# A change to a kernel

A Trainium2 kernel in raw Bass. Each change is traced through the code before it is run; then its result is given, and at the end why.

## The inputs

From the reference program:

~~~python
kernel_name = 'mk_flamingo_gated_d4_seqx_r8_d158c9'
~~~

The reference program's inputs, by name, type and shape:

~~~text
x: float32 [32, 64, 128]
ctx_1024: float32 [32, 64, 128]
mask_BxSxS2_bf0: bool [32, 64, 64]
mask_BxS2_bf1: bool [32, 64]
g_xattn: float32 [4]
g_ffn: float32 [4]
L0_ffn_gate_w: float32 [16, 128]
L0_ffn_w_gate_up: float32 [16, 128, 128]
L0_ffn_w_down: float32 [16, 64, 128]
L0_ffn_shared_w_gate: float32 [352, 128]
L0_ffn_shared_w_up: float32 [352, 128]
L0_ffn_shared_w_down: float32 [128, 352]
L0_ffn_shared_gate_w: float32 [1, 128]
L1_xattn_wq: float32 [128, 128]
L1_xattn_bq: float32 [128]
L1_xattn_wk: float32 [128, 128]
L1_xattn_bk: float32 [128]
L1_xattn_wv: float32 [128, 128]
L1_xattn_bv: float32 [128]
L1_xattn_wo: float32 [128, 128]
L1_xattn_bo: float32 [128]
L1_ffn_Wr: float32 [128, 8]
L1_ffn_br: float32 [8]
L1_ffn_W1: float32 [8, 128, 512]
L1_ffn_b1: float32 [8, 512]
L1_ffn_g1: float32 [8, 512]
L1_ffn_be1: float32 [8, 512]
L1_ffn_W2: float32 [8, 512, 128]
L1_ffn_b2: float32 [8, 128]
L1_ffn_g2: float32 [8, 128]
L1_ffn_be2: float32 [8, 128]
L2_xattn_W_Q: float32 [128, 128]
L2_xattn_W_K: float32 [128, 128]
L2_xattn_W_V: float32 [128, 128]
L2_xattn_W_O: float32 [128, 128]
L2_ffn_Wg: float32 [4, 128]
L2_ffn_bg: float32 [4]
L2_ffn_Wi: float32 [512, 128]
L2_ffn_Wo: float32 [128, 512]
L2_ffn_A: float32 [4, 4, 128]
L2_ffn_B: float32 [4, 512, 4]
L3_xattn_ln_x_g: float32 [128]
L3_xattn_ln_x_b: float32 [128]
L3_xattn_ln_l_g: float32 [128]
L3_xattn_ln_l_b: float32 [128]
L3_xattn_qn_g: float32 [64]
L3_xattn_kn_g: float32 [64]
L3_xattn_Wq: float32 [128, 1024]
L3_xattn_Wkv: float32 [128, 2048]
L3_xattn_Wout: float32 [1024, 128]
L3_xattn_bout: float32 [128]
L3_ffn_qw: float32 [128, 128]
L3_ffn_qb: float32 [128]
L3_ffn_kw: float32 [128, 32]
L3_ffn_kb: float32 [32]
L3_ffn_vw: float32 [128, 32]
L3_ffn_vb: float32 [32]
L3_ffn_ow: float32 [128, 128]
L3_ffn_ob: float32 [128]
L3_ffn_gate_w: float32 [128, 8]
L3_ffn_w1: float32 [8, 128, 256]
L3_ffn_w2: float32 [8, 256, 128]
L3_ffn_norm1_w: float32 [128]
L3_ffn_norm2_w: float32 [128]
~~~

## The kernel

This version passes the check below. Parts that the changes do not touch are left out, as marked.

~~~python
from contextlib import ExitStack
import concourse.bass as bass
from concourse import mybir
F32 = mybir.dt.float32
I32 = mybir.dt.int32
U32 = mybir.dt.uint32
U8 = mybir.dt.uint8
ALU = mybir.AluOpType
ACT = mybir.ActivationFunctionType
AX = mybir.AxisListType.X
P = 128
BATCH, SEQ, D = 32, 64, 128
TILES = 4
TOK = TILES * P
PAIR = P // SEQ
BLOCKS = BATCH * SEQ // TOK
# ... lines 17 to 28 left out
L3X = dict(lxg=1, lxb=1, llg=1, llb=1, qn=1, kn=1, bout=D, wq=1024, wkv=2048, wout=8 * D)
# ... lines 30 to 41 left out
        self.engine, self.sem, self.n = None, sem, n
    def on(self, engine):
        self.engine = engine
# ... lines 45 to 69 left out
        self.bank0, self.all_used = bank0, all_used
# ... lines 71 to 89 left out
def build(nc, args, out):
    ctx = ExitStack()
    with ctx:
# ... lines 93 to 120 left out
        xn = sb("xn", [P, TILES, D])
        x_next = sb("x_next", [P, TILES, D])
        xn_next = sb("xn_next", [P, TILES, D])
        xnT = sb("xnT", [P, TOK])
        cxT = sb("cxT", [P, TILES * PAIR, 2, SEQ])
        mask2_words = sb("mask2", [P, TILES, SEQ // 4], I32)
        mask2 = mask2_words[:, :, :].bitcast(U8)
        mask3_words = sb("mask3", [P, TILES * PAIR, SEQ // 4], I32)
        mask3 = mask3_words[:, :, :].bitcast(U8)
        neg2 = sb("neg2", [P, TILES, SEQ])
        any2 = sb("any2", [P, TILES])
        neg3 = sb("neg3", [P, TILES * PAIR, 2, SEQ])
# ... lines 133 to 144 left out
        banks = [ctx.enter_context(nc.psum_tensor(f"bank{i}", [P, 512], F32)) for i in range(8)]
# ... lines 146 to 151 left out
        k_x3 = pieces_of(w_x3, L3X)
# ... lines 153 to 167 left out
        def due(sem, n):
            return n + now["block"] * total[sem.num]
# ... lines 170 to 182 left out
        flow = named("rows_ready:16 rows_turned:16 rowsT_ready:16 dve_steps variance_ready root_ready")
        rows_ready, rows_turned, rowsT_ready, steps_sem, variance_ready, root_ready = flow
# ... lines 185 to 226 left out
        def norm_pair(dve, link, pair):
            yield from layer_norm(dve, link, [(x, xn, t) for t in pair_tiles(pair)])
            dve.sem_inc(rows_ready, 1)
        def norm_pair_by_pool(dve, link, pair):
            yield from layer_norm(dve, link, [(x, xn, t) for t in pair_tiles(pair)], by_pool=True)
            dve.sem_inc(rows_ready, 1)
        def norm_pair_twice(dve, link, pair):
            yield from layer_norm(dve, link, [(x, xn, t) for t in pair_tiles(pair)], by_pool=True, twice=True)
            dve.sem_inc(rows_ready, 1)
        def rms_pair(dve, link, pair):
            ms = scratch()[:, 0:2]
            link.last_of([dve.scalar_tensor_tensor(norm_rows[:, t % 2, :], xn[:, t, :], 1.0, xn[:, t, :], ALU.mult,
# ... lines 239 to 244 left out
            link.last_of([dve.scalar_tensor_tensor(xn[:, t, :], xn[:, t, :], root[:, t % 2:t % 2 + 1], k_f3["n1"],
                                                   ALU.mult, ALU.mult) for t in pair_tiles(pair)])
            dve.sem_inc(rows_ready, 1)
        def rms_last(dve, link):
            rows = work[:, 8192:8704].rearrange("p (t d) -> p t d", t=TILES)
            ms = scratch()[:, 0:4]
            link.last_of([dve.scalar_tensor_tensor(rows[:, t, :], xn[:, t, :], 1.0, xn[:, t, :], ALU.mult,
# ... lines 252 to 256 left out
            link.last_of([dve.scalar_tensor_tensor(rows[:, t, :], xn[:, t, :], root[:, t:t + 1], k_f3["n2"],
# ... lines 258 to 279 left out
        def turn_pair(pe, turn, rows, pair, bank):
            pe.wait_ge(rows_ready, due(rows_ready, 2 * turn + pair - 1))
            for t in pair_tiles(pair):
                m = pe.transpose(bank[:, (t % 2) * P:(t % 2 + 1) * P], rows[:, t, :], ident)
            m.then_inc(rows_turned, 1)
        def take_pair(act, turn, pair, bank):
            act.wait_ge(rows_turned, due(rows_turned, 2 * turn + pair + 1))
            act.copy(xnT[:, pair * 2 * P:(pair + 1) * 2 * P], bank[:, 0:2 * P]).then_inc(rowsT_ready, 1)
        def take_pairs(act, turn):
            for pair in range(2):
                act.wait_ge(rows_turned, due(rows_turned, 2 * turn + pair + 1))
                act.copy(xnT[:, pair * 2 * P:(pair + 1) * 2 * P], banks[pair][:, 0:2 * P]).then_inc(rowsT_ready, 1)
# ... lines 292 to 315 left out
        class KeysValues:
# ... lines 317 to 325 left out
            def take_keys_of_pair(self, act, pair, bank):
                own = slice(2 * P * pair, 2 * P * pair + 2 * P)
                act.wait_ge(self.k_done, self.count(self.k_done, pair + 1))
                act.activation(kT[:, own], bank[:, own], ACT.Identity, bias=self.k_bias).then_inc(self.k_ready, 1)
            def values(self, pe, half, bank):
                for b in range(4):
                    at = (4 * half + b) * SEQ
                    for h2 in range(2):
                        m = pe.matmul(bank[64 * h2:64 * h2 + 64, b * P:(b + 1) * P], self.src[:, at:at + SEQ],
                                      self.w["wv"], start=True, stop=True)
                m.then_inc(self.v_done, 1)
            def take_keys(self, act, bank):
                act.wait_ge(self.k_done, self.count(self.k_done, 1))
                act.activation(kT, bank[:, :], ACT.Identity,
                               bias=0.0 if self.k_bias is None else self.k_bias).then_inc(self.k_ready, 1)
# ... lines 341 to 348 left out
            def key_blocks(self, engine, t):
                engine.tensor_tensor(kx[:, 2 * t:2 * t + 2, :, :],
                                     kT[:, t * P:(t + 1) * P].rearrange("p (b k) -> p b k", k=SEQ)
                                     .unsqueeze(2).to_broadcast([P, PAIR, GROUP, SEQ]),
                                     k_const["hmask"].unsqueeze(1).unsqueeze(3).to_broadcast([P, PAIR, GROUP, SEQ]),
# ... lines 354 to 358 left out
        kv3 = KeysValues(k_a3, xnT, k_a3["bk"], due, 2)
        def attention(prev, turn_no, after, w, kv, kv_waits, q_bias, neg, finish, into=None):
            here = kv_waits is None
# ... lines 362 to 369 left out
            def body(block, q_done, q_ready, scored,
                     s_ready, p_ready, turned, pT_ready, mixed, oT_ready, done, taken):
                def heads(a):
                    return a.rearrange("p (h k) -> p h k", k=SEQ)
# ... lines 374 to 376 left out
                def _(pe):
                    def scores(t):
                        if t >= 2:
                            pe.wait_ge(s_ready, due(s_ready, 2 * t - 2))
                        if neg is not None:
                            for g in range(HEADS // GROUP):
                                pe.matmul(banks[2 * (t % 2) + g][:, :], ident,
                                          neg[:, t, :].unsqueeze(1).to_broadcast([P, GROUP, SEQ]), start=True, stop=False)
# ... lines 385 to 387 left out
                        for b in range(PAIR):
                            for g in range(HEADS // GROUP):
                                r = slice(64 * g, 64 * g + 64)
                                m = pe.matmul(banks[2 * (t % 2) + g][64 * b:64 * b + 64, :],
                                              qT[r, (2 * t + b) * SEQ:(2 * t + b + 1) * SEQ],
                                              kx[r, 2 * t + b, :, :], start=(neg is None), stop=True)
                        m.then_inc(scored, 1)
                    def turn(t):
                        if t == 0:
                            pe.wait_ge(q_ready, due(q_ready, 2))
                        if t == 0 and here:
                            pe.wait_ge(kv.k_ready, due(kv.k_ready, 2))
                        for half in range(2):
                            pe.wait_ge(p_ready, due(p_ready, 2 * t + half + 1))
                            if t >= 1:
                                pe.wait_ge(pT_ready, due(pT_ready, 2 * t + half - 1))
                            for c in range(4 * half, 4 * half + 4):
                                m = pe.transpose(banks[4 + half][:, (c % 4) * P:(c % 4 + 1) * P],
                                                 p_sb[t % 2][:, c * P:(c + 1) * P], ident)
                            m.then_inc(turned, 1)
                    def mix(t):
                        pe.wait_ge(pT_ready, due(pT_ready, 2 * t + 2))
                        if here:
# ... lines 411 to 415 left out
                        for b in range(PAIR):
                            for i in range(2):
                                for c in range(HP // 2):
                                    at = (2 * c + i) * P + b * SEQ
                                    pe.matmul(o_bank(t)[32 * c:32 * c + 32, b * SEQ:(b + 1) * SEQ],
                                              v_blocks[:, t, b, c, i, :], pT[t % 2][:, at:at + SEQ],
                                              start=(i == 0), stop=(i == 1))
                        for i in range(2):
                            for c in range(HP // 2):
                                at = (2 * c + i) * P
                                m = pe.matmul(o_bank(t)[32 * c:32 * c + 32, P:2 * P], row_sum[:, i, :],
                                              pT[t % 2][:, at:at + P], start=(i == 0), stop=(i == 1))
                        m.then_inc(mixed, 1)
                    def project(t):
                        pe.wait_ge(oT_ready, due(oT_ready, t + 1))
                        pe.matmul(o_bank(t)[:, 2 * P:2 * P + D], oT[t % 2], w["wo"],
                                  start=True, stop=True).then_inc(done, 1)
                    def queries(pair):
                        own = slice(2 * P * pair, 2 * P * pair + 2 * P)
                        pe.wait_ge(rowsT_ready, due(rowsT_ready, 2 * turn_no + pair + 1))
                        pe.matmul(banks[4][:, own], w["wq"], xnT[:, own], start=True, stop=True).then_inc(q_done, 1)
                    if not here:
                        for signal in kv_waits:
# ... lines 439 to 445 stand in the diff
                    if here:
                        kv.keys_of_pair(pe, 0, banks[5])
                        wait_for(pe, prev.all_used)
                        kv.values(pe, 0, banks[6])
                    scores(0)
                    wait_for(pe, prev.all_used)
                    turn_pair(pe, turn_no, xn, 1, banks[7])
                    queries(1)
                    if here:
                        kv.keys_of_pair(pe, 1, banks[5])
                        kv.values(pe, 1, banks[7])
                    for step in range(TILES + 3):
                        if step == 4:
                            mix(2)
                        if 0 <= step - 1 < TILES:
                            turn(step - 1)
                        if 0 <= step - 2 < TILES and step != 4:
                            mix(step - 2)
                        if 0 <= step - 3 < TILES:
                            project(step - 3)
                        if step + 1 < TILES:
                            scores(step + 1)
                @block.gpsimd
                def _(pool):
                    for pair in range(2):
                        give_root(pool, 2)
                @block.scalar
# ... lines 473 to 479 stand in the diff
                        if here:
                            kv.take_keys_of_pair(act, pair, banks[5])
                    def exps(t):
                        for half in range(2):
                            act.wait_ge(s_ready, due(s_ready, 2 * t + half + 1))
                            own = slice(512 * half, 512 * half + 512)
                            act.activation(p_sb[t % 2][:, own], s_sb[t % 2][:, own], ACT.Exp).then_inc(p_ready, 1)
                    def take_pT(t):
                        if t >= 2:
                            act.wait_ge(mixed, due(mixed, t - 1))
                        for half in range(2):
                            act.wait_ge(turned, due(turned, 2 * t + half + 1))
                            act.copy(pT[t % 2][:, 512 * half:512 * half + 512],
                                     banks[4 + half][:, :]).then_inc(pT_ready, 1)
                    for step in range(TILES + 1):
                        if 0 <= step - 1 < TILES:
                            take_pT(step - 1)
                        if step < TILES:
                            exps(step)
                @block.vector
                def _(dve):
                    link = dve_steps.on(dve)
                    if here:
# ... lines 503 to 507 left out
                    def shift(t):
                        dve.wait_ge(scored, due(scored, t + 1))
                        for half in range(2):
                            if t >= 2:
                                dve.wait_ge(turned, due(turned, 2 * (t - 2) + half + 1))
                            s = heads(banks[2 * (t % 2) + half][:, :])
                            d = heads(s_sb[t % 2][:, 512 * half:512 * half + 512])
                            hs = slice(8 * half, 8 * half + 8)
                            link(dve.tensor_reduce(mx[:, t, hs], s, AX, ALU.max))
                            ins = dve.tensor_tensor(d, s, mx[:, t, hs].unsqueeze(2).to_broadcast([P, 8, SEQ]),
# ... lines 518 to 524 left out
                    for step in range(TILES + 3):
                        if step < TILES:
                            shift(step)
                        if step == 0 and here:
# ... lines 529 to 533 left out
                        if step == 1 and into is not None:
                            rows, bias = into
                            dve.wait_ge(rows_turned, due(rows_turned, 2 * turn_no + 2))
                            link(dve.tensor_tensor(rows[:, :, :], rows[:, :, :],
                                                   bias[:, :].unsqueeze(1).to_broadcast([P, TILES, D]), ALU.add))
# ... lines 539 to 553 left out
        def add_gated(scale):
            def finish(dve, link, t, y):
                return dve.scalar_tensor_tensor(x[:, t, :], y, scale(t), x[:, t, :], ALU.mult, ALU.add)
            return finish
        def add_to_z(dve, link, t, y):
            return dve.tensor_tensor(xn[:, t, :], y, xn[:, t, :], ALU.add)
# ... lines 560 to 568 left out
        def load_block(sp, i):
# ... lines 570 to 577 left out
            sp.dma_start(mask3_words[:, :, :], m3[i:i + 1].to_broadcast([P, TILES * PAIR, SEQ // 4]))\
# ... lines 579 to 593 left out
        def context_values(pe, half):
            if half == 0:
# ... lines 596 to 598 left out
            kv1.values(pe, half, banks[2 + half])
# ... lines 600 to 605 left out
        def take_context(act):
            act.wait_ge(c_turned, ahead(c_turned, 1))
            act.copy(cT[:, :], banks[3][:, :]).then_inc(c_taken, 1)
        def take_normed_context(act):
            act.wait_ge(cn_turned, ahead(cn_turned, 1))
            act.activation(cxT[:, :, 0, :], banks[2][:, :].rearrange("p (b s) -> p b s", s=SEQ), ACT.Identity,
                           bias=k_x3["lxb"], scale=k_x3["lxg"]).then_inc(c_taken, 1)
# ... lines 613 to 652 left out
        def ffn0(i, prev, turn_no, after):
# ... lines 654 to 672 left out
            def body(block, routed, halves_ready, sig_ready, comb_ready, up_done, sil_ready, weighted, hid_ready,
# ... lines 674 to 677 left out
                def _(pe):
                    turn_pairs(pe, None, turn_no, xn_next)
# ... lines 680 to 684 left out
                    pe.wait_ge(rowsT_ready, due(rowsT_ready, 2 * turn_no + 2))
                    for t in range(TILES):
                        m = pe.matmul(banks[6][:, t * 17:(t + 1) * 17], xnT[:, t * P:(t + 1) * P], k_l0["router"],
                                      start=True, stop=True)
                    m.then_inc(routed, 1)
                    def up(s):
# ... lines 691 to 694 left out
                        xt = xnT[:, t * P:(t + 1) * P]
# ... lines 696 to 729 left out
                def _(act):
                    load_table(act, ACT.Silu)
                    take_pairs(act, turn_no)
                    act.wait_ge(halves_ready, due(halves_ready, 1))
                    act.activation(sig, halves, ACT.Tanh, scale=0.5).then_inc(sig_ready, 1)
# ... lines 735 to 740 left out
                    def take_T(s):
# ... lines 742 to 745 left out
                        act.copy(hidT[s % 2][:, 0:n], banks[4 + s % 2][:, 0:n]).then_inc(hidT_ready, 1)
# ... lines 747 to 822 left out
        def ffn1(prev, turn_no, after):
            lg = small[:, 72:104].rearrange("p (t e) -> p t e", t=TILES)
            half = small[:, 136:140].rearrange("p (t s) -> p t s", t=TILES)
# ... lines 826 to 841 left out
            def body(block, routed, half_ready, sig_ready, up_done, hT_ready, squares_summed, squared, down_done,
# ... lines 843 to 847 left out
                def _(pe):
# ... lines 849 to 851 left out
                    turn_pairs(pe, prev, turn_no, xn)
                    wait_for(pe, prev.all_used)
                    pe.wait_ge(rowsT_ready, due(rowsT_ready, 2 * turn_no + 2))
                    for t in range(TILES):
                        m = pe.matmul(banks[3][:, t * 8:(t + 1) * 8], xnT[:, t * P:(t + 1) * P], k_f1["wr"],
                                      start=True, stop=True)
                    m.then_inc(routed, 1)
                    def up(e):
                        for c in range(4):
# ... lines 861 to 865 left out
                            pe.matmul(banks[n % 3][:, :], k_f1["w1"][:, e * 512 + c * P:e * 512 + (c + 1) * P], xnT[:, :],
# ... lines 867 to 903 left out
                def _(act):
                    kv2.take_keys(act, banks[2])
                    take_pairs(act, turn_no)
                    def relus(e):
                        for c in range(4):
# ... lines 909 to 912 left out
                            act.activation(hT[e % 2][:, c, :], banks[n % 3][:, :], ACT.Relu,
                                           bias=k_f1["b1"][:, n:n + 1]).then_inc(hT_ready, 1)
# ... lines 915 to 919 left out
                    act.activation(sig, half, ACT.Tanh).then_inc(sig_ready, 1)
# ... lines 921 to 928 left out
                    for h in range(GROUP):
                        ins = act.activation(kx[:, :, h, :], kT.rearrange("p (b k) -> p b k", k=SEQ), ACT.Identity,
                                             scale=k_const["hmask"][:, h:h + 1])
                        if h == 5:
                            act.wait_ge(combT_done, due(combT_done, 1))
                            act.copy(combT, banks[0][0:16, :]).then_inc(combT_ready, 1)
# ... lines 935 to 945 left out
                def _(dve):
# ... lines 947 to 953 left out
                    link(dve.tensor_tensor(half, best[:, :, 0:1], best[:, :, 1:2], ALU.subtract))
                    dve.tensor_scalar(half, half, 0.5, None, ALU.mult).then_inc(half_ready, 1)
# ... lines 956 to 1038 left out
            stage("routed:1 half:1 sig:1 up:32 hT:32 sq_sum:8 squared:8 down:8 var1:8 root1:8 y_raw:8 var2:8 "
                  "root2:8 x_added:7 coef:1 combTd:1 combTr:1 means_done:1 means_added:1", body)
            return ends[0]
        def ffn2(prev, turn_no, after):
# ... lines 1043 to 1054 left out
            def body(block, routed, shifted, exp_ready, comb_ready, up_done, r_ready,
                     sum_ready, turned, gT_ready, down_done, taken):
                @block.tensor
                def _(pe):
                    def route(pair):
                        pe.wait_ge(rowsT_ready, due(rowsT_ready, 2 * turn_no + pair + 1))
                        for t in pair_tiles(pair):
                            m = pe.matmul(banks[6 + pair][:, t * 4:(t + 1) * 4], xnT[:, t * P:(t + 1) * P], k_f2["wg"],
                                          start=True, stop=True)
                        m.then_inc(routed, 1)
                    def up(t, experts):
                        for e in experts:
# ... lines 1067 to 1069 left out
                            pe.matmul(banks[e][:, :], xnT[:, t * P:(t + 1) * P], w_f2e[:, e, :],
# ... lines 1071 to 1088 left out
                    turn_pair(pe, turn_no, xn, 0, banks[4])
# ... lines 1090 to 1092 left out
                    turn_pair(pe, turn_no, xn, 1, banks[5])
# ... lines 1094 to 1103 left out
                def _(act):
                    def relus(t, experts):
                        for e in experts:
# ... lines 1107 to 1110 left out
                            act.activation(r[t % 2][e], banks[e][:, :], ACT.Relu, scale=weight).then_inc(r_ready, 1)
# ... lines 1112 to 1115 left out
                    def take(t):
# ... lines 1117 to 1119 left out
                        act.copy(gT[t % 2], banks[4 + t % 2][:, :]).then_inc(gT_ready, 1)
                    take_pair(act, turn_no, 0, banks[4])
                    relus(0, (0, 1))
                    take_pair(act, turn_no, 1, banks[5])
# ... lines 1124 to 1198 left out
        def perceiver(prev, turn_no, after):
# ... lines 1200 to 1216 left out
            def body(block, latents_ready, pool_link, ones_set, q_done, q_copied, q_squared, q_summed, q_normed, q_turned,
                     q_ready, k_done, k_squared, k_summed, k_rooted, k_normed, k_turned, kT_ready, v_done, v_ready, scored,
# ... lines 1219 to 1222 left out
                    return 6 if t == 1 else 4
                def head_at(c, p2):
                    return 2 * c + (p2 ^ (c // 4))
                def y_bank(t):
                    return banks[6 if t == TILES - 1 else 5]
                def o_of(j):
                    return banks[6 + j][:, 0:4 * (XD + 1)].rearrange("p (c d) -> p c d", c=4)
                @block.tensor
                def _(pe):
                    def queries(t):
                        for j in range(2):
                            if t >= 2:
                                pe.wait_ge(scores_taken, due(scores_taken, 2 * (2 * t - 4) + j + 1))
                            pe.matmul(banks[q_bank(t) + j][:, :], xnT[:, t * P:(t + 1) * P], half_of(k_x3["wq"], j),
                                      start=True, stop=True).then_inc(q_done, 1)
                    def values(b):
                        for j in range(2):
                            if b == 1:
                                pe.wait_ge(v_ready, due(v_ready, j + 1))
                            elif b >= 2:
                                pe.wait_ge(pT_ready, due(pT_ready, 2 * (b - 2) + j + 1))
# ... lines 1244 to 1249 stand in the diff
                            pe.matmul(banks[j][:, :], cxT[:, b, :, :], half_of(k_x3["wkv"], j),
                                      start=True, stop=True).then_inc(k_done, 1)
                    def turn_rows(rows, j, bank):
                        for c in range(4 * j, 4 * j + 4):
                            m = pe.transpose(bank[:, (c % 4) * P:(c % 4 + 1) * P], rows[:, c * P:(c + 1) * P], ident)
                        return m
                    def turn_keys(b):
                        for j in range(2):
                            pe.wait_ge(k_normed, due(k_normed, 2 * b + j + 1))
                            if b >= 1:
                                pe.wait_ge(scores_taken, due(scores_taken, 2 * b - 1 + j))
                            if b % 2 == 0 and b // 2 < TILES:
                                pe.wait_ge(q_ready, due(q_ready, b + j + 1))
                            if b % 2 == 1 and (b - 1) // 2 + 2 < TILES:
                                pe.wait_ge(q_copied, due(q_copied, 2 * ((b - 1) // 2 + 2) + j + 1))
                            if b in (5, 7) and j == 1:
                                pe.wait_ge(taken, due(taken, (b - 3) // 2))
                            turn_rows(k_rows, j, banks[4 + j]).then_inc(k_turned, 1)
                    def turn_queries(t):
                        for j in range(2):
                            pe.wait_ge(q_normed, due(q_normed, 2 * t + j + 1))
# ... lines 1271 to 1273 left out
                    def scores(b):
                        pe.wait_ge(kT_ready, due(kT_ready, 2 * b + 2))
                        pe.wait_ge(q_ready, due(q_ready, 2 * (b // 2) + 2))
                        for c in range(4):
                            for cc in (c, c + 4):
                                for h2 in range(2):
                                    r, p2 = slice(64 * h2, 64 * h2 + 64), h2 ^ (cc // 4)
                                    at = cc * P + (b % 2) * SEQ
                                    m = pe.matmul(banks[4 + cc // 4][64 * p2:64 * p2 + 64, c * P:(c + 1) * P],
                                                  qT[r, at:at + SEQ], kT[r, cc * P:(cc + 1) * P], start=True, stop=True)
# ... lines 1284 to 1292 left out
                    def mix(b):
                        for j in range(2):
# ... lines 1295 to 1300 left out
                                pe.wait_ge(o_ready, due(o_ready, 2 * b))
                            if j == 1 and b >= 1:
                                pe.wait_ge(oT_ready, due(oT_ready, b))
                            for c in range(4 * j, 4 * j + 4):
                                for p2 in range(2):
                                    at = c * P + 64 * p2
                                    m = pe.matmul(o_of(j)[64 * p2:64 * p2 + 64, c % 4, :], pT[:, at:at + SEQ],
                                                  v[b % 2][:, head_at(c, p2), :], start=True, stop=True)
                            m.then_inc(mixed, 1)
                    def turn_o(b):
                        pe.wait_ge(o_ready, due(o_ready, 2 * b + 2))
                        for j in range(4):
                            m = pe.transpose(banks[7][:, j * P:(j + 1) * P], o_rows[:, j * P:(j + 1) * P], ident)
                        m.then_inc(o_turned, 1)
                    def project(t, after):
                        pe.wait_ge(oT_ready, due(oT_ready, 2 * t + 2))
                        pe.wait_ge(scores_taken, due(scores_taken, 2 * after + 2))
                        if t >= 1:
                            pe.wait_ge(taken, due(taken, t))
                        for k in range(8):
                            m = pe.matmul(y_bank(t)[:, 0:D], oT[t % 2][:, k // 2, k % 2, :, :],
                                          k_x3["wout"][:, k * D:(k + 1) * D], start=(k == 0), stop=(k == 7))
                        m.then_inc(done, 1)
                    wait_for(pe, prev.bank0)
                    turn_pair(pe, turn_no, xn, 0, banks[0])
                    pe.wait_ge(rowsT_ready, due(rowsT_ready, 2 * turn_no + 1))
                    pe.wait_ge(latents_ready, due(latents_ready, 1))
                    keys(0)
                    queries(0)
                    values(0)
# ... lines 1331 to 1337 stand in the diff
                    keys(1)
                    for i in range(n + 1):
                        if i < n:
                            scores(i)
                        if i >= 1:
                            mix(i - 1)
                        if i + 1 < n:
                            values(i + 1)
                        if i % 2 == 0 and i // 2 + 2 < TILES:
                            queries(i // 2 + 2)
                        if i % 2 == 1 and (i + 1) // 2 < TILES:
# ... lines 1349 to 1354 stand in the diff
                            keys(i + 2)
                        if i + 1 < n:
                            turn_keys(i + 1)
                        if i < n:
                            turn_probs(i)
                        if i == n:
                            project(TILES - 1, n - 1)
                @block.scalar
                def _(act):
                    def take_latents(pair):
                        act.wait_ge(rows_turned, due(rows_turned, 2 * turn_no + pair + 1))
# ... lines 1366 to 1373 stand in the diff
                        for j in range(2):
                            act.wait_ge(k_done, due(k_done, 2 * b + j + 1))
                            act.activation(half_of(ksq, j), banks[j][:, :], ACT.Square).then_inc(k_squared, 1)
                    def take_queries(t):
                        if t >= 2:
                            act.wait_ge(q_turned, due(q_turned, 2 * (t - 2) + 2))
                        for j in range(2):
                            bank = banks[q_bank(t) + j][:, :]
                            act.wait_ge(q_done, due(q_done, 2 * t + j + 1))
                            if t == 0:
                                act.activation(half_of(q_sq, j), bank, ACT.Square).then_inc(q_squared, 1)
                            act.copy(half_of(q_rows[t % 2], j), bank).then_inc(q_copied, 1)
                    def square_queries(t):
                        act.wait_ge(q_copied, due(q_copied, 2 * t + 2))
                        act.wait_ge(q_summed, due(q_summed, t))
                        act.activation(q_sq, q_rows[t % 2], ACT.Square).then_inc(q_squared, 2)
                    def place_queries(t):
                        if t >= 1:
                            act.wait_ge(scored, due(scored, 2 * t))
                        for j in range(2):
                            act.wait_ge(q_turned, due(q_turned, 2 * t + j + 1))
                            act.activation(half_of(qT, j), banks[4 + j][:, :], ACT.Identity,
                                           scale=scaled[:, 4:5]).then_inc(q_ready, 1)
                    def take_keys(b):
                        if b >= 1:
                            act.wait_ge(scored, due(scored, b))
                        for j in range(2):
                            act.wait_ge(k_turned, due(k_turned, 2 * b + j + 1))
                            act.copy(half_of(kT, j), banks[4 + j][:, :]).then_inc(kT_ready, 1)
                    def exps(b):
                        act.wait_ge(mx_ready, due(mx_ready, b + 1))
                        for j in range(2):
                            for c in range(4 * j, 4 * j + 4):
                                ins = act.activation(s_sb[b % 2][:, c * P:(c + 1) * P], s_sb[b % 2][:, c * P:(c + 1) * P],
                                                     ACT.Exp, bias=negmax[b % 2][:, c:c + 1])
                            ins.then_inc(p_ready, 1)
                    def take_probs(b):
                        for j in range(2):
                            act.wait_ge(p_turned, due(p_turned, 2 * b + j + 1))
                            if b >= 1:
                                act.wait_ge(mixed, due(mixed, 2 * b - 1 + j))
                            act.copy(half_of(pT, j), banks[2 + j][:, :]).then_inc(pT_ready, 1)
                    def take_o(b):
                        act.wait_ge(o_turned, due(o_turned, b + 1))
                        if b % 2 == 0 and b >= 4:
                            act.wait_ge(done, due(done, b // 2 - 1))
                        act.copy(oT[(b // 2) % 2][:, :, :, b % 2, :],
                                 banks[7][:, :].rearrange("p (j h q) -> p j h q", j=4, h=2)).then_inc(oT_ready, 1)
                    take_latents(0)
                    square_keys(0)
                    take_queries(0)
                    take_latents(1)
                    take_queries(1)
                    place_queries(0)
                    take_keys(0)
                    square_keys(1)
                    square_queries(1)
                    for i in range(n + 1):
                        if i < n:
                            exps(i)
                        if i % 2 == 0 and i // 2 + 2 < TILES:
# ... lines 1435 to 1440 stand in the diff
                            square_keys(i + 2)
                        if i + 1 < n:
                            take_keys(i + 1)
                        if i < n:
                            take_probs(i)
                        if i in (0, 2):
                            square_queries(i // 2 + 2)
                @block.gpsimd
                def _(pool):
                    link = Chain(pool_link, due(pool_link, 0)).on(pool)
                    pool.wait_ge(rowsT_ready, due(rowsT_ready, 2 * turn_no + 2))
                    for i in range(2):
                        ins = pool.memset(v[i][:, :, XD:XD + 1], 1.0)
                    ins.then_inc(ones_set, 1)
                    link(pool.memset(half_power, -0.5))
                    def root_keys(b):
                        pool.wait_ge(k_summed, due(k_summed, b + 1))
                        if b >= 1:
                            pool.wait_ge(k_normed, due(k_normed, 2 * b))
                        pool.tensor_tensor(k_rs, k_ssq, half_power, ALU.pow).then_inc(k_rooted, 1)
                    def scale_queries(t):
                        pool.wait_ge(q_summed, due(q_summed, t + 1))
                        link(pool.tensor_tensor(q_rs, q_ssq, half_power, ALU.pow))
                        q3 = q_rows[t % 2].rearrange("p (h d) -> p h d", d=XD)
                        pool.tensor_tensor(q3, q3, q_rs.unsqueeze(2).to_broadcast([P, HEADS, XD]),
                                           ALU.mult).then_inc(q_normed, 2)
                    root_keys(0)
# ... lines 1468 to 1478 stand in the diff
                @block.vector
                def _(dve):
                    link = dve_steps.on(dve)
                    def sums(dst, sq):
                        link(dve.tensor_reduce(dst, sq.rearrange("p (h d) -> p h d", d=XD), AX, ALU.add))
                        return dve.tensor_scalar(dst, dst, 1.0 / XD, 1e-16, ALU.mult, ALU.max)
                    def sum_keys(b):
                        dve.wait_ge(k_squared, due(k_squared, 2 * b + 2))
                        return sums(k_ssq, ksq)
                    def sum_queries(t):
                        dve.wait_ge(q_squared, due(q_squared, 2 * t + 2))
                        if t >= 1:
                            dve.wait_ge(q_normed, due(q_normed, 2 * t))
                        return sums(q_ssq, q_sq)
                    def scale_half(dst, src, by):
                        return dve.tensor_tensor(dst.rearrange("p (h d) -> p h d", d=XD),
                                                 src.rearrange("p (h d) -> p h d", d=XD),
                                                 by.unsqueeze(2).to_broadcast([P, 8, XD]), ALU.mult)
                    def scale_keys(b, j):
                        if b >= 1:
                            dve.wait_ge(k_turned, due(k_turned, 2 * b - 1 + j))
                        scale_half(half_of(k_rows, j), banks[j][:, :], k_rs[:, 8 * j:8 * j + 8]).then_inc(k_normed, 1)
# ... lines 1501 to 1526 left out
                                              o_of(j)[:, :, 0:XD], rden[j].unsqueeze(2).to_broadcast([P, 4, XD]),
                                              ALU.mult).then_inc(o_ready, 1)
                    def take(t):
                        dve.wait_ge(done, due(done, t + 1))
                        dve.scalar_tensor_tensor(x[:, t, :], y_bank(t)[:, 0:D], tg[:, 3:4], x[:, t, :],
                                                 ALU.mult, ALU.add).then_inc(taken, 1)
                    sum_keys(0).then_inc(k_summed, 1)
                    link.last_of([sum_queries(0)])
                    dve.sem_inc(q_summed, 1)
                    run(rsqrt(dve, link, q_rs, q_ssq, tmp[:, 0:16]))
                    for j in range(2):
                        dve.wait_ge(q_copied, due(q_copied, 2))
                        q = half_of(q_rows[0], j)
                        scale_half(q, q, q_rs[:, 8 * j:8 * j + 8]).then_inc(q_normed, 1)
                    dve.wait_ge(k_rooted, due(k_rooted, 1))
                    for j in range(2):
                        scale_keys(0, j)
                    take_values(0)
                    for i in range(n + 1):
                        if i + 1 < n:
                            sum_keys(i + 1).then_inc(k_summed, 1)
                        if i < n:
# ... lines 1549 to 1556 stand in the diff
                            if i in (4, 6):
# ... lines 1558 to 1563 stand in the diff
                        if i in (7, 8):
                            take(i - 5)
                            dve.wait_ge(taken, due(taken, 2 * i - 12))
                            run(after(dve, link, i - 7))
                ends.append(Ends((k_normed, 16), (taken, 4)))
            stage("latents:2 plink:4 ones_set:1 q_done:8 q_copied:8 q_sq:8 q_summed:4 q_normed:8 q_turned:8 q_ready:8 "
                  "k_done:16 k_sq:16 k_summed:8 k_rooted:8 k_normed:16 k_turned:16 kT_ready:16 v_done:16 v_ready:16 "
                  "scored:8 scores_taken:16 mx_ready:8 p_ready:16 p_turned:16 pT_ready:16 mixed:16 o_ready:16 "
                  "o_turned:8 oT_ready:8 done:4 taken:4", body)
            return ends[0]
        def ffn3(i, prev, turn_no):
            probs = small[:, 72:104].rearrange("p (t e) -> p t e", t=TILES)
            tot = small[:, 136:140].rearrange("p (t s) -> p t s", t=TILES)
            wts = small[:, 140:148].rearrange("p (t s) -> p t s", t=TILES)
            comb = small[:, 256:288].rearrange("p (t e) -> p t e", t=TILES)
            chosen = small[:, 288:320].rearrange("p (t e) -> p t e", t=TILES)
            tmp = small[:, 320:352].rearrange("p (t e) -> p t e", t=TILES)
            ran = small[:, 352:392].rearrange("p (t e) -> p t e", t=TILES + 1)
            gT = [work[:, 512 * i:512 * i + 512] for i in range(16)]
            capacity = float(int(1.25 * BATCH * SEQ * 2 / 8))
            EXPERTS, LEAD, FIRST = 8, 3, 4
            more = i + 1 < BLOCKS
            ends = []
            def body(block, routed, tanh_done, chosen_ready, ranked, up_done, g_ready, down_done, added):
# ... lines 1588 to 1590 left out
                def _(pe):
                    def half_ups(pair):
                        own = slice(2 * P * pair, 2 * P * pair + 2 * P)
                        for n in range(FIRST):
                            m = pe.matmul(banks[n][:, own], k_f3["w1"][:, n * P:(n + 1) * P], xnT[:, own],
# ... lines 1596 to 1598 left out
                    turn_pair(pe, turn_no, xn, 0, banks[4])
                    pe.wait_ge(rowsT_ready, due(rowsT_ready, 2 * turn_no + 1))
                    wait_for(pe, prev.bank0)
                    half_ups(0)
                    turn_pair(pe, turn_no, xn, 1, banks[5])
                    wait_for(pe, prev.all_used)
                    pe.wait_ge(rowsT_ready, due(rowsT_ready, 2 * turn_no + 2))
                    for t in range(TILES):
                        m = pe.matmul(banks[6][:, t * 8:(t + 1) * 8], xnT[:, t * P:(t + 1) * P], k_f3["wr"],
# ... lines 1608 to 1610 left out
                    def up(e):
                        for n in (2 * e, 2 * e + 1):
# ... lines 1613 to 1616 left out
                            pe.matmul(banks[n % 2][:, :], k_f3["w1"][:, n * P:(n + 1) * P], xnT[:, :],
# ... lines 1618 to 1652 left out
                def _(pool):
                    if more:
                        pool.wait_ge(rows_turned, due(rows_turned, 2 * turn_no + 2))
# ... lines 1656 to 1661 left out
                def _(act):
                    load_table(act, ACT.Gelu)
                    for pair in range(2):
                        take_pair(act, turn_no, pair, banks[4 + pair])
                    act.wait_ge(routed, due(routed, 1))
                    act.activation(probs, banks[6][:, 0:32].rearrange("p (t e) -> p t e", t=TILES), ACT.Tanh,
                                   scale=0.5).then_inc(tanh_done, 1)
# ... lines 1669 to 1678 left out
                def _(dve):
# ... lines 1680 to 1701 left out
                    for e in range(EXPERTS):
# ... lines 1703 to 1705 left out
                        for t in range(TILES):
                            ins = dve.scalar_tensor_tensor(xn[:, t, :], y_of(e)[:, t, :], comb[:, t, e:e + 1], xn[:, t, :],
# ... lines 1708 to 1717 left out
        def prepare(block, first_loaded, prep_loaded, set_up, means, evacuated, tanh_done):
# ... lines 1719 to 1745 left out
            def _(pe):
# ... lines 1747 to 1772 left out
                for half in range(2):
                    for c in range(4):
                        m = pe.matmul(banks[2 + half][:, :], ones[:, :], w_f1d[:, c, 4 * half:4 * half + 4, 0:D],
# ... lines 1776 to 1786 left out
            def _(dve):
# ... lines 1788 to 1794 left out
                for half in range(2):
                    dve.tensor_tensor(expert_bias[:, 4 * half:4 * half + 4, :],
                                      banks[half][:, :].rearrange("p (e d) -> p e d", d=D),
                                      b2[:, 512 * half:512 * half + 512].rearrange("p (e d) -> p e d", d=D),
# ... lines 1799 to 1807 left out
                dve.tensor_scalar(bout3[:, :], k_x3["bout"], tg[:, 3:4], None, ALU.mult)
                for at, bq in ((0, k_x1["bq"]), (1, k_a3["bq"])):
                    dve.tensor_scalar(scaled[:, at:at + 1], bq, HD ** -0.5, None, ALU.mult)
                dve.scalar_tensor_tensor(scaled[:, 4:5], k_x3["qn"], XD ** -0.5, k_x3["kn"], ALU.mult, ALU.mult)
# ... lines 1812 to 1816 left out
                for half in range(2):
                    for c in range(4):
                        w = w_f1d[:, c, 4 * half:4 * half + 4, 0:D]
                        dve.scalar_tensor_tensor(w, banks[2 + half][:, :].rearrange("p (e d) -> p e d", d=D),
# ... lines 1821 to 1825 left out
        for i in range(BLOCKS):
# ... lines 1827 to 1834 left out
            prev = attention(prev, 6, rms_pair, k_a3, kv3, None, scaled[:, 1:2], None, add_to_z, into=(xn, bo3))
# ... lines 1836 to 1871 left out
def layouts(a):
# ... lines 1873 to 1879 left out
    same = (n[None, :] // SEQ) == (n[:, None] // SEQ)
    decay = np.where(same & (gap >= 0), 0.9 ** np.maximum(gap, 0), 0.0)
    pmask = (n[:, None] // SEQ) == (n[None, :16] // HD)
# ... lines 1883 to 1921 left out
    out["x"] = more(a["x"].reshape(BATCH * SEQ, D), TOK)
    out["ctx"] = more(a["ctx_1024"].reshape(BATCH * SEQ, D), TOK)
    out["mask2"] = more(a["mask_BxSxS2_bf0"].reshape(BATCH * SEQ, SEQ), TOK).view(np.int32)
    out["mask3"] = more(a["mask_BxS2_bf1"], TILES * PAIR).view(np.int32)
    return out
def kernel(**inputs):
# ... lines 1928 to 1936 left out
    out = nc.dram_tensor("out_0_dram", (BATCH * SEQ, D), _mybir.dt.float32, kind="ExternalOutput").ap()
    build(nc, args, out)
    r = _run(nc, [arrays], core_ids=[0])
    return r.results[0]["out_0_dram"].reshape(BATCH, SEQ, D)
~~~

## The check

Each version is built for the chip and then run in the instruction-level simulator with its race detector on. The run must end, and the outputs must be finite and agree with the reference within bounds. A version can fail by a data race, a semaphore race, a deadlock, NaN or inf, wrong values, a read of memory that it has not written, or a refusal by the build. The simulator fills memory that was never written with NaN and refuses most reads of bytes that still belong to an earlier tile.

## Change 1, to the kernel above

~~~diff
--- before.py
+++ after.py
@@ -439,7 +439,8 @@
                             wait_for(pe, signal)
                     wait_for(pe, prev.bank0)
                     keep_clock(pe, banks[1], FILL_BEFORE_ROWS[turn_no])
-                    turn_pair(pe, turn_no, xn, 0, banks[0])
+                    if not here:
+                        turn_pair(pe, turn_no, xn, 0, banks[0])
                     if kv is kv1:
                         pe.wait_ge(weights_loaded, due(weights_loaded, 16 * 4))
                     queries(0)
@@ -473,7 +474,8 @@
                 def _(act):
                     for pair in range(2):
                         own = slice(2 * P * pair, 2 * P * pair + 2 * P)
-                        take_pair(act, turn_no, pair, banks[7 * pair])
+                        if pair == 1 or not here:
+                            take_pair(act, turn_no, pair, banks[7 * pair])
                         act.wait_ge(q_done, due(q_done, pair + 1))
                         act.activation(qT[:, own], banks[4][:, own], ACT.Identity, scale=HD ** -0.5,
                                        bias=0.0 if q_bias is None else q_bias).then_inc(q_ready, 1)
@@ -1244,6 +1246,8 @@
                             pe.matmul(banks[2 + j][:, :], cxT[:, b, :, :],
                                       k_x3["wkv"][:, 1024 + 512 * j:1536 + 512 * j], start=True, stop=True).then_inc(v_done, 1)
                     def keys(b):
+                        if b == 4:
+                            pe.wait_ge(latents_ready, due(latents_ready, 2))
                         for j in range(2):
                             if b >= 1:
                                 pe.wait_ge(k_normed, due(k_normed, 2 * b - 1 + j))
@@ -1331,7 +1335,6 @@
                     wait_for(pe, prev.all_used)
                     turn_pair(pe, turn_no, xn, 1, banks[6])
                     pe.wait_ge(rowsT_ready, due(rowsT_ready, 2 * turn_no + 2))
-                    pe.wait_ge(latents_ready, due(latents_ready, 2))
                     queries(1)
                     turn_queries(0)
                     turn_keys(0)
@@ -1349,6 +1352,9 @@
                             turn_queries((i + 1) // 2)
                         if i in (4, 6, 7):
                             project((i - 3) // 2, i)
+                        if i == n:
+                            pe.wait_ge(k_normed, due(k_normed, 2 * n))
+                            turn_pair(pe, turn_no + 1, xn, 0, banks[0])
                         if i >= 1:
                             turn_o(i - 1)
                         if i + 2 < n:
@@ -1366,8 +1372,14 @@
                         half = banks[6 * pair][:, 0:2 * P]
                         act.activation(xnT[:, pair * 2 * P:(pair + 1) * 2 * P], half, ACT.Identity,
                                        bias=k_x3["llb"], scale=k_x3["llg"]).then_inc(rowsT_ready, 1)
-                        act.activation(cxT[:, 4 * pair:4 * pair + 4, 1, :], half.rearrange("p (b s) -> p b s", s=SEQ),
-                                       ACT.Identity, bias=k_x3["llb"], scale=k_x3["llg"]).then_inc(latents_ready, 1)
+                        latents = cxT[:, 4 * pair:4 * pair + 4, 1, :]
+                        if pair == 0:
+                            act.activation(latents, half.rearrange("p (b s) -> p b s", s=SEQ), ACT.Identity,
+                                           bias=k_x3["llb"], scale=k_x3["llg"]).then_inc(latents_ready, 1)
+                        else:
+                            act.wait_ge(rowsT_ready, due(rowsT_ready, 2 * turn_no + 2))
+                            act.copy(latents, xnT[:, 2 * P:4 * P].rearrange("p (b s) -> p b s", s=SEQ))\
+                                .then_inc(latents_ready, 1)
                     def square_keys(b):
                         if b >= 1:
                             act.wait_ge(k_summed, due(k_summed, b))
@@ -1435,6 +1447,8 @@
                             take_queries(i // 2 + 2)
                         if i % 2 == 1 and (i + 1) // 2 < TILES:
                             place_queries((i + 1) // 2)
+                        if i == n:
+                            take_pair(act, turn_no + 1, 0, banks[0])
                         if i >= 1:
                             take_o(i - 1)
                         if i + 2 < n:
@@ -1468,11 +1482,12 @@
                     root_keys(1)
                     scale_queries(1)
                     root_keys(2)
+                    root_keys(3)
                     scale_queries(2)
-                    root_keys(3)
                     root_keys(4)
+                    root_keys(5)
                     scale_queries(3)
-                    for b in range(5, n):
+                    for b in range(6, n):
                         root_keys(b)
                     for pair in range(2):
                         give_root(pool, 2)
@@ -1549,8 +1564,6 @@
                             mask_and_max(i)
                         if i >= 1:
                             divide(i - 1)
-                        if i in (0, 1, 3):
-                            sum_queries((i + 3) // 2).then_inc(q_summed, 1)
                         if i + 1 < n:
                             dve.wait_ge(k_rooted, due(k_rooted, i + 2))
                             scale_keys(i + 1, 0)
@@ -1558,6 +1571,8 @@
                                 take((i - 4) // 2)
                             scale_keys(i + 1, 1)
                             take_values(i + 1)
+                        if i in (0, 1, 3):
+                            sum_queries((i + 3) // 2).then_inc(q_summed, 1)
                         if i == 0:
                             link(dve.tensor_tensor(x[:, :, :], x[:, :, :],
                                                    bout3[:, :].unsqueeze(1).to_broadcast([P, TILES, D]), ALU.add))
~~~

### Trace

1. The hunks in order.
 - a: attention with `here` (turn 6) drops its pair-0 `turn_pair` into bank 0.
 - b: its ACT loop drops the pair-0 `take_pair`.
 - c: `keys(4)` gains `latents_ready` 2.
 - d: PE drops that wait before `queries(1)`.
 - e: PE at `i == n` waits `k_normed` 16 and turns pair 0 of `turn_no + 1` into bank 0.
 - f: the pair-1 latents are copied from `xnT[:, 256:512]` instead of bank 6.
 - g: ACT at `i == n` takes bank 0 into `xnT[:, 0:256]`.
 - h: Pool puts `root_keys(3)` before `scale_queries(2)` and `root_keys(5)` before `scale_queries(3)`.
 - i: DVE's `sum_queries` moves after `take_values(i + 1)`.

2. Hunks c and d: who still needed the removed wait? `queries(1)` writes banks 6 and 7, and `turn_pair(..., 1, banks[6])` put the rows in bank 6. ACT formerly read bank 6 twice. It now reads it once, in the activation that increments `rowsT_ready`, and PE still waits `rowsT_ready` at `2 * turn_no + 2`. The second read goes to SBUF. Bank 6 is therefore free when `queries(1)` writes it.

3. Readers of `cxT[:, 4:8, 1, :]` are `keys(b)` and `values(b)` for b of 4 or more. PE issues `keys(i + 2)` late in trip i, so `keys(4)` is in trip 2. `values(i + 1)` reaches b = 4 in trip 3, after the new wait. Earlier `keys` and `values` read only the first four blocks, covered by `latents_ready` 1. `latents:2` still matches two increments.

4. Hunk f: is the ACT read of its own write ordered? The Trainium skill says same-engine dependencies often need a wait, and the code has one: `act.wait_ge(rowsT_ready, due(rowsT_ready, 2 * turn_no + 2))`. The shapes are 256 columns as 4 by 64 on both sides. The values are the same affine result as before, since `llb` and `llg` are already in `xnT`. The copy is legal for ScalarE, SBUF to SBUF.

5. Hunk e: bank 0 in the last trip. Its users in the perceiver are `keys` (PE write), `square_keys` (ACT read), `scale_keys` (DVE read) and the first turn. `keys(7)` is in trip 5, and `scale_keys(7, ·)` in DVE trip 6 brings `k_normed` to 16. ACT's square precedes that through `k_squared`, `k_summed` and `k_rooted`. The other printed banks include 2 and 3 for values and probabilities, 4 and 5 for scores, 5 and 6 for y, 6 and 7 for o. The wait on 16 clears bank 0.

6. Can PE hang on `rows_ready`? With the perceiver at turn 5 (its call is left out), turn 6 pair 0 waits for 11. DVE posts that in trip 7: `mask_and_max(7)`, `divide(6)`, `take(2)`, then `after(..., 0)`. `take(2)` needs `done` 3, from `project(2, 7)` in PE trip 7. That needs `oT_ready` 6 (`take_o(5)`, ACT trip 6), `scores_taken` 16 (DVE trip 7, earlier) and `taken` 2 (DVE trip 6). `give_root` on Pool follows `root_keys(7)`, which needs `k_summed` 8 and `k_normed` 14. None needs PE's trip 8.

7. The rest of trip 8: ACT `take_pair` waits `rows_turned` 13, posted by that PE turn, then `take_o(7)` waits `o_turned` 8. PE's `turn_o(7)` waits `o_ready` 16 from `divide(7)`, which needs `mix(7)`; that was issued before the new turn, and its `pT_ready` 16 came in ACT trip 7. No cycle appears.

8. Hunk g: does anyone still read `xnT[:, 0:256]`? Perceiver queries 0 and 1 do, long finished: ACT has consumed `q_done` for all of them by trip 2, and the turn that ACT waits on is later on PE. The new latents copy reads only the upper half. On `xn`, DVE in trip 8 writes tiles 2 and 3 while PE reads tiles 0 and 1. The later in-place bias add on all `xn` waits `rows_turned` 14, still posted only after pair 1 is turned in attention.

9. Attention after removal. `queries(0)` waits `rowsT_ready` 13, now met by the perceiver's ACT. It writes bank 4, whose last scores were consumed at `scores_taken` 16, a value PE already awaited in `project`. Bank 5 held y for t = 2; `project(3, 7)` waits `taken` 3, so `keys_of_pair` in bank 5 does not collide. `scores(0)` rewrites bank 0 after PE saw `rowsT_ready` 13, which follows ACT's read. ACT's pair 0 goes straight to `q_done` 1, and pair 1 keeps its take from bank 7. `keep_clock` on bank 1 follows `wait_for(pe, prev.bank0)`, the `k_normed` 16 pair; its body is left out.

10. Hunks h and i, first trips. DVE trip 0 does `sum_keys(1)`, `mask_and_max(0)`, waits `k_rooted` 2, scales keys 1, takes values 1, then does `sum_queries(1)`. Pool does roots 0 and 1, then `scale_queries(1)` on `q_summed` 2. Root 1 does not depend on the moved sum, so `k_rooted` 2 arrives. ACT's `square_queries(2)`, at the end of its trip 0, waits `q_summed` 2, and nothing DVE does in trip 0 needs ACT after that point: `values(1)` waits only `v_ready`, and `q_squared` 4 came before ACT's loop. Hidden lines of `take_values` remain unseen.

11. Trip 1: DVE waits `k_rooted` 3. Pool reaches root 2 after `scale_queries(1)`, with `k_normed` 4 from trip 0. Then `sum_queries(2)` needs `q_squared` 6 and `q_normed` 4, both available. Root 3 needs `k_summed` 4, posted at the start of DVE trip 2, and `k_normed` 6 from trip 1. `scale_queries(2)` follows. PE needs it at `turn_queries(2)` in trip 3. DVE's trip 2 start needs `square_keys(3)` from ACT trip 1, so there is no loop.

12. Trip 3 and the last query: `sum_queries(3)` needs `q_normed` 6 and `q_squared` 8; the latter is from ACT trip 2, which waits `q_summed` 3 from DVE trip 1. Pool root 5 needs `k_summed` 6, the first act of DVE trip 4, and `k_normed` 10 from DVE trip 3. That sum needs `keys(5)` and `square_keys(5)` in trip 3, after `turn_queries(2)` only. `scale_queries(3)` then serves `turn_queries(3)` in PE trip 5. DVE trip 4's start does not depend on PE trip 5.

13. Buffers under the reorder: is `q_ssq` overwritten early? `sum_queries(t)` waits `q_normed` 2t, after Pool's use. `q_sq` is rewritten by ACT only after `q_summed` t. `k_ssq` for key block i + 2 is written after DVE waited `k_rooted` i + 2. `k_rs` is rewritten after `k_normed` 2b. Each reuse keeps its own wait.

14. The forecast is a pass. The riskiest new access is the early transpose into bank 0 with its copy into `xnT`; `pe.wait_ge(k_normed, due(k_normed, 2 * n))` and the `rows_ready` wait in `turn_pair` close it. The remaining risk lies in left-out lines such as `take_values` and `keep_clock`.

Verdict before the run: it passes the check (chance of passing: 86 in 100).

### Result

The version passed the check. It also gave the right result on a Trainium2 chip.

## Why change 1 passed

A near version failed with a data race:

~~~text
PsumBankConflict: PSUM bank conflict (core 0): PE WRITE(bank0) and the earlier Activation READ(bank0) both use PSUM bank 0, partitions 0-31, and nothing orders them: the earlier instruction is Activation instruction #168 and engine PE is only synchronized with Activation instructions through #167.
Prior Instruction I-9104 : ACT Activation out=[dt.float32@xnT_set:[[512, 128], [1, 256]]] in=[dt.float32@bank0_set:[[512, 128], [1, 256]], dt.float32@w_x3_set+3:[[4230, 128], [1, 1]], dt.float32@w_x3_set+2:[[4230, 128], [1, 1]], 0] func=ActivationFunctionType.Identity  update:S[rowsT_ready_1]++1
[cut]
~~~

From that version to this one:

~~~diff
--- before.py
+++ after.py
@@ -1328,7 +1328,7 @@
                     wait_for(pe, prev.bank0)
                     turn_pair(pe, turn_no, xn, 0, banks[0])
+                    pe.wait_ge(rowsT_ready, due(rowsT_ready, 2 * turn_no + 1))
                     pe.wait_ge(latents_ready, due(latents_ready, 1))
                     keys(0)
-                    pe.wait_ge(rowsT_ready, due(rowsT_ready, 2 * turn_no + 1))
                     queries(0)
                     values(0)
@@ -1371,13 +1371,14 @@
                         act.wait_ge(rows_turned, due(rows_turned, 2 * turn_no + pair + 1))
                         half = banks[6 * pair][:, 0:2 * P]
-                        def to_context():
-                            act.activation(cxT[:, 4 * pair:4 * pair + 4, 1, :], half.rearrange("p (b s) -> p b s", s=SEQ),
-                                           ACT.Identity, bias=k_x3["llb"], scale=k_x3["llg"]).then_inc(latents_ready, 1)
-                        if pair == 0:
-                            to_context()
                         act.activation(xnT[:, pair * 2 * P:(pair + 1) * 2 * P], half, ACT.Identity,
                                        bias=k_x3["llb"], scale=k_x3["llg"]).then_inc(rowsT_ready, 1)
-                        if pair == 1:
-                            to_context()
+                        latents = cxT[:, 4 * pair:4 * pair + 4, 1, :]
+                        if pair == 0:
+                            act.activation(latents, half.rearrange("p (b s) -> p b s", s=SEQ), ACT.Identity,
+                                           bias=k_x3["llb"], scale=k_x3["llg"]).then_inc(latents_ready, 1)
+                        else:
+                            act.wait_ge(rowsT_ready, due(rowsT_ready, 2 * turn_no + 2))
+                            act.copy(latents, xnT[:, 2 * P:4 * P].rearrange("p (b s) -> p b s", s=SEQ))\
+                                .then_inc(latents_ready, 1)
                     def square_keys(b):
                         if b >= 1:
~~~

The place most easily broken is the pair-0 bank reuse in the perceiver. ACT reads `banks[0]` twice, once into `xnT` and once into the latents half of `cxT`. Then `keys(0)` has PE write bank 0. Each read must be known complete to PE first.

In this version PE waits `rowsT_ready` at `2 * turn_no + 1` and `latents_ready` at 1 before `keys(0)`. Each wait covers one read, so their order on ACT does not matter.

In the near version pair 0 ran `to_context()` first and the `xnT` activation second, while PE waited only `latents_ready` before `keys(0)`; the `rowsT_ready` wait came after it. The message names that second read: Activation #168, 256 columns of `bank0_set` into `xnT_set`, updating `rowsT_ready_1`, with PE synchronized only through #167, which is likely `to_context()`. The unordered PE write is likely that of `keys(0)`.

Pair 1 faces the same question in bank 6. Here the latents come from `xnT` after `act.wait_ge(rowsT_ready, due(rowsT_ready, 2 * turn_no + 2))`, so PE's own `rowsT_ready` wait covers the only bank read before `queries(1)`.

The rule, in the message and the Trainium skill's PSUM page, is that two engines must not touch one bank and quadrant unordered. The near version on a chip: not run.

The trace in hindsight. The forecast was right. Step 2 decided the bank question for pair 1: one bank 6 read remains and PE waits its semaphore. Step 5 then closed the new transpose with `k_normed` 16. 

The trace did not examine the pair-0 counterpart, the two ACT reads of bank 0 before `keys(0)`, which is where the near version failed; the two PE waits there close it.

Step 6 assumed turn 5 for the perceiver and rested on a left-out call. Steps 9 and 10 left `keep_clock` and `take_values` open. The pass settles these for the check, and the chip gave the right result.

To carry over. When two reads of one PSUM bank signal different semaphores, check that the next writer of that bank is ordered after both, for example by waiting, directly or through a chain of waits, for both, or for the one that is issued last and completes after the other. Repeat the check whenever the reads are reordered or a wait is moved past the write.
